# A change to a kernel

A Trainium2 kernel in raw Bass. Each change is traced through the code before it is run; then its result is given, and at the end why.

## The inputs

From the reference program:

~~~python
kernel_name = 'mk_early_fusion_d2_tok_img768_r4_163ef3'
~~~

The reference program's inputs, by name, type and shape:

~~~text
x: float32 [2, 32, 128, 128]
txt: float32 [2, 77, 192]
L0_tok_conv_w: float32 [128, 32, 8, 8]
L0_tok_conv_b: float32 [128]
L0_tok_ln1_g: float32 [2, 128]
L0_tok_ln1_b: float32 [2, 128]
L0_tok_qkv_w: float32 [2, 128, 1536]
L0_tok_out_w: float32 [2, 512, 128]
L0_tok_out_b: float32 [2, 128]
L0_tok_ln2_g: float32 [2, 128]
L0_tok_ln2_b: float32 [2, 128]
L0_tok_ff1_w: float32 [2, 128, 512]
L0_tok_ff1_b: float32 [2, 512]
L0_tok_ff2_w: float32 [2, 512, 128]
L0_tok_ff2_b: float32 [2, 128]
L0_tok_lnf_g: float32 [128]
L0_tok_lnf_b: float32 [128]
L0_tok_head_w: float32 [128, 192]
L0_tok_head_b: float32 [192]
L0_attn_W_qkv: float32 [576, 192]
L0_attn_b_qkv: float32 [576]
L0_ffn_ln1_g: float32 [192]
L0_ffn_ln1_b: float32 [192]
L0_ffn_qkv_w: float32 [576, 192]
L0_ffn_proj_w: float32 [192, 192]
L0_ffn_proj_b: float32 [192]
L0_ffn_ln2_g: float32 [192]
L0_ffn_ln2_b: float32 [192]
L0_ffn_gate_w: float32 [8, 192]
L0_ffn_gate_b: float32 [8]
L0_ffn_w1: float32 [8, 768, 192]
L0_ffn_b1: float32 [8, 768]
L0_ffn_w2: float32 [8, 192, 768]
L0_ffn_b2: float32 [8, 192]
L1_attn_Wq: float32 [192, 48]
L1_attn_Wkv: float32 [192, 384]
L1_attn_Wproj: float32 [192, 192]
L1_attn_bproj: float32 [192]
L1_ffn_v_w: float32 [192]
L1_ffn_v_b: float32 []
L1_ffn_gate_w: float32 [192, 8]
L1_ffn_gate_b: float32 [8]
L1_ffn_w1: float32 [8, 192, 768]
L1_ffn_b1: float32 [8, 768]
L1_ffn_w2: float32 [8, 768, 192]
L1_ffn_b2: float32 [8, 192]
L1_ffn_out_w: float32 [2, 192]
L1_ffn_out_b: float32 [192]
L1_ffn_bk_scale: float32 [192]
~~~

## The kernel

This version passes the check below. Parts that the changes do not touch are left out, as marked.

~~~python
import concourse.bass as bass
from concourse import mybir
from contextlib import ExitStack
F32 = mybir.dt.float32
F32R = mybir.dt.float32r
U32 = mybir.dt.uint32
ALU = mybir.AluOpType
ACT = mybir.ActivationFunctionType
AX = mybir.AxisListType
B = 2
TOK = 256
TXT = 77
N = TOK + TXT
NP = N + 1
# ... lines 15 to 20 left out
C = 192
CH = 96
ROWS = (128, 128, TXT)
NT = 3 * B
HEADS = 12
HD = 16
PAIRS = HEADS // 2
EXPERTS = 8
HID = 768
HC = HID // 128
# ... lines 31 to 37 left out
CL = 19
CN = 18
SL = CL * CN
CHAINS = 2 * B
# ... lines 42 to 48 stand in the diff
TURN = {tag: n for n, tag in enumerate(("ret", "proj", "att1"))}
X_TURN = {tag: n for n, tag in enumerate(("ln1", "ln2", "ffn1"))}
def fusion_kernel(nc, a, out):
    ctx = ExitStack()
    with ctx:
# ... lines 54 to 57 left out
        P = ctx.enter_context(nc.psum_tensor("P", [128, 8, 512], F32))
# ... lines 59 to 64 left out
        rows = sb("rows", [128, 7, C])
        tokrows = sb("tokrows", [128, 5, D])
        gate_rows = sb("gate_rows", [128, 3, EXPERTS])
# ... lines 68 to 71 left out
        b1s = sb("b1s", [128, 2, EXPERTS, HC])
        b1now = [sb(f"b1now{i}", [128, HC]) for i in range(2)]
        b2s = sb("b2s", [32 + EXPERTS, 2, C])
        gmask = sb("gmask", [CH, HG, HD1])
        outw_rows = sb("outw_rows", [B, 2, B, C])
        yn = sb("yn", [128, NT, C + 64])
        ynt = yn[:, 0:4, 0:D]
# ... lines 79 to 93 left out
        raw1 = [sb(f"raw1_{i}", [128, 2, HID]) for i in range(2)]
        raw2 = [sb(f"raw2_{i}", [128, HC, C]) for i in range(2)]
# ... lines 96 to 99 left out
        wgate = sb("wgate", [128, 2, 2 * EXPERTS + 4 * CHAINS])
# ... lines 101 to 105 left out
        def place(name, parts, *shape, dt=F32, col=None):
            if col is not None:
                cursor[0] = col
            t = nc.alloc_sbuf_tensor_at(name, [parts, *shape], dt, offset=base + 4 * cursor[0])
            size = 1
            for n in shape:
                size *= n
            cursor[0] += (size + 7) // 8 * 8
            assert cursor[0] <= ARENA
            return t[(slice(None),) * (1 + len(shape))]
# ... lines 116 to 130 left out
        qT = place("qT", 128, 4, 512)
        bd = place("bd", 128, B, 4, 128)
        tok_end = cursor[0]
        hid_hi = [place(f"hid_hi{b}", 128, HC, NP, dt=F32R, col=0 if b == 0 else None) for b in range(B)]
# ... lines 135 to 145 stand in the diff
        x_lo = place("x_lo", 128, 2, COLS, dt=F32R)
        shared = cursor[0]
        qkT = place("qkT", CH, 4, COLS, col=0)
        sT = place("sT", 128, B * 3, N)
# ... lines 150 to 173 left out
        selr = place("selr", HEADS, HEADS, 128, dt=F32R, col=max(tok_end, cursor[0]))
        selw = place("selw", HEADS, HEADS, 128)
        wva = place("wva", 128, 2, C, col=cursor[0] - HEADS * 128)
        wpa = place("wpa", CH, 2, C)
# ... lines 178 to 184 stand in the diff
        smap = place("smap", CHAINS, CN, 2, 2, 2, 2)
        sy = place("sy", CHAINS, CN, 2, 2)
        ssum = place("ssum", CHAINS, 24)
        snorm = place("snorm", CHAINS, 6, CN)
# ... lines 189 to 193 left out
        gf = place("gf", B, 2, N)
# ... lines 195 to 198 left out
        S = {}
        def s(name):
            if name not in S:
                S[name] = sem(name)
            return S[name]
# ... lines 204 to 206 left out
        def layernorm_stats(dve, tag, src):
            tiles = LN_TILES[tag]
            for t in tiles:
                nc.vector.bn_stats(stats[:, t, :], src[:, t, :]).then_inc(s("ln_stats"), 1)
            dve.wait_ge(s("ln_stats"), LN_BASE[tag] + len(tiles))
            for t in tiles:
                nc.vector.bn_aggr(mv[:, t, :], stats[:, t, :]).then_inc(s("ln_mean"), 1)
        def layernorm_apply(dve, tag, dst, src):
            tiles = LN_TILES[tag]
            dve.wait_ge(s("ln_mean"), LN_BASE[tag] + len(tiles))
            dve.wait_ge(s("ln_rstd"), LN_ORDER[tag] + 1)
            for t in tiles:
                if tag in ("ln1", "ln2_0", "ln2_1", "ffn1"):
                    nc.vector.tensor_scalar(dst[:, t, C:], src[:, t, 128:C], mv[:, t, 0:1], rstd[:, t:t + 1], ALU.subtract, ALU.mult)
                nc.vector.tensor_scalar(dst[:, t, 0:src.shape[-1]], src[:, t, :], mv[:, t, 0:1], rstd[:, t:t + 1],
                                        ALU.subtract, ALU.mult).then_inc(s("ln_norm"), 1)
        def layernorm(dve, tag, dst, src):
            layernorm_stats(dve, tag, src)
            layernorm_apply(dve, tag, dst, src)
        def prstd(pool, tag):
            tiles = LN_TILES[tag]
            t = slice(tiles[0], tiles[-1] + 1)
            pool.wait_ge(s("ln_mean"), LN_BASE[tag] + len(tiles))
# ... lines 230 to 232 left out
        def reshuffled(u, quarter):
# ... lines 234 to 236 left out
            m = (first + skip - quarter) // 4
            part = slice(32 * quarter, 32 * quarter + 32)
            return mixed[part, b, m:m + n], P[part, 4 + u % 4, skip:skip + 4 * (n - 1) + 1:4]
# ... lines 240 to 247 stand in the diff
                                                   yn[0:r, i, k * CH:(k + 1) * CH], ident[0:r, 0:r])
                last.then_inc(s("turned"), 1)
        def aevacuate(act, tag, images=range(B)):
            for b in images:
                act.wait_ge(s("turned"), B * TURN[tag] + b + 1)
                for k in range(2):
                    nc.scalar.activation(tT[:, k, b * NP:b * NP + N], P[0:CH, turn_banks(tag, b) + k, 0:N], ACT.Copy)\
                        .then_inc(s("turned_out"), 1)
        def turn_banks(tag, b):
            return 4 if (tag, b) == ("proj", 1) else 2 * b
# ... lines 258 to 261 left out
        def xevacuate(act, tag, b, banks, cols):
            for k in range(2):
                src = P[:, banks + k, 0:N]
                for dst, sem_ in ((xf, "xf"), (x_hi, "x_hi")):
                    dst = dst[:, k, b * NP:b * NP + N]
                    if cols is None:
                        last = nc.scalar.activation(dst, src, ACT.Copy)
                    else:
                        last = nc.scalar.activation(dst, src, ACT.Identity, bias=mcols[:, cols + 2 + k:cols + 3 + k],
                                                    scale=mcols[:, cols + k:cols + k + 1])
                    last.then_inc(s(sem_), 1)
        def xlo(dve, tag, b):
# ... lines 274 to 276 left out
            cols = slice(b * NP, (b + 1) * NP)
            nc.vector.tensor_tensor(x_lo[:, :, cols], xf[:, :, cols], x_hi[:, :, cols].bitcast(F32), ALU.subtract)\
                .then_inc(s("x_lo"), 1)
        def xturn(pe, tag, tiles, bank):
            for n, i in enumerate(tiles):
                pe.wait_ge(s("ln_norm"), LN_BASE[tag] + LN_TILES[tag].index(i) + 1)
                r = ROWS[i % 3]
# ... lines 284 to 286 left out
        def spectral(pool):
            count = [0]
            g = nc.gpsimd
            def step(ins):
                count[0] += 1
                ins.then_inc(s("spec_step"), 1)
            def link(ins):
                step(ins)
                pool.wait_ge(s("spec_step"), count[0])
# ... lines 296 to 318 left out
            for zo in range(2):
                for zi in range(2):
                    scale = snorm[:, 4 if (zo, zi) == (0, 1) else 3]
                    dst = smap[:, :, :, zo, :, zi].rearrange("p n r w -> p r w n")
# ... lines 323 to 353 left out
            lo, hi = sE[:, rows_, 0], sE[:, rows_, 1]
# ... lines 355 to 373 left out
            g.tensor_scalar(gf, gf, 10.0, -10.0, ALU.min, ALU.max).then_inc(s("feats_ready"), 1)
# ... lines 375 to 379 left out
        def gelu(act, moe, e, par, b, c):
            m = f"m{moe}"
            unit, pair = (2 * e + b) * HC + c, (2 * e + b) * (HC // 2) + c // 2
            act.wait_ge(s(m + "_h1"), unit + 1)
            if c % 2 == 0 and not (isinstance(e, int) and pair < 3):
# ... lines 385 to 388 left out
        def hidden_bias(act, moe, e, par):
            nc.scalar.activation(b1now[par][:, :], b1s[:, moe, bass.ds(e, 1), :], ACT.Copy).then_inc(s(f"m{moe}_b1"), 1)
            act.wait_ge(s(f"m{moe}_b1"), e + 1)
        def moe_act(act, moe):
            m = f"m{moe}"
            if moe == 1:
                for b in range(B):
                    act.wait_ge(s("x_turned"), B * X_TURN["ffn1"] + b + 1)
                    xevacuate(act, "ffn1", b, 2 * b, None)
# ... lines 398 to 400 left out
                for c in range(HC):
                    gelu(act, moe, 0, 0, 0, c)
            weights_hi(act, moe, 1, 1)
            for c in range(HC):
                gelu(act, moe, 0, 0, 1, c)
            act.wait_ge(s(m + "_cwT"), 1)
            for b in range(B):
                part = slice(32 * b, 32 * b + EXPERTS)
                nc.scalar.activation(cwT[part, 0:N], P[part, 7, 0:N], ACT.Copy).then_inc(s(m + "_cwT_out"), 1)
            def expert(e, par, last):
                hidden_bias(act, moe, e, par)
# ... lines 412 to 440 stand in the diff
            bank, first = LOGIT_BANKS[moe][b], 24 * b
            dve.wait_ge(s(m + "_logits"), b + 1)
            dve.wait_ge(s("pads_zeroed"), 4)
            full = P[:, bank, first:first + 16].rearrange("p (t e) -> p t e", e=EXPERTS)
            v.tensor_tensor(lg[:, 3 * b:3 * b + 2, :], full, gate_rows[:, moe, :].unsqueeze(1).broadcast_to([128, 2, EXPERTS]), ALU.add)\
# ... lines 446 to 449 left out
            if moe == 0:
                for i in IMAGE[b]:
                    step(v.max(m8[:, i, :], lg[:, i, :]))
                settle()
                v.tensor_tensor(gtmp[:, t], m8[:, t, 1], m8[:, t, 0], ALU.subtract).then_inc(s(m + "_gate_in"), 1)
            else:
                step(v.tensor_reduce(gtmp[:, t], lg[:, t, :], AX.X, ALU.max))
                settle()
                v.tensor_tensor(lg[:, t, :], lg[:, t, :], gtmp[:, t].unsqueeze(2).broadcast_to([128, 3, 8]), ALU.subtract)\
                    .then_inc(s(m + "_gate_in"), 1)
        def gate_weights(dve, moe, b, step, settle):
            v, m = nc.vector, f"m{moe}"
            t = slice(3 * b, 3 * b + 3)
            wide = lambda ap: ap.broadcast_to([128, 3, EXPERTS])
            if moe == 1:
                dve.wait_ge(s(m + "_gate_exp"), b + 1)
                step(v.tensor_reduce(gtmp[:, t], lg[:, t, :], AX.X, ALU.add))
                settle()
                step(v.reciprocal(gtmp[:, t], gtmp[:, t]))
                settle()
                step(v.tensor_tensor(lg[:, t, :], lg[:, t, :], wide(gtmp[:, t].unsqueeze(2)), ALU.mult))
                settle()
                for i in IMAGE[b]:
                    step(v.max(m8[:, i, :], lg[:, i, :]))
                settle()
            for i in IMAGE[b]:
                step(v.max_index(i8[:, i, :], m8[:, i, :], lg[:, i, :]))
            settle()
            step(v.tensor_copy(idf[:, t, :], i8[:, t, 0:2]))
            if moe == 0:
                dve.wait_ge(s(m + "_gate_exp"), b + 1)
                step(v.tensor_scalar(s01[:, t, 0], gtmp[:, t], 1.0, None, ALU.add))
                settle()
                step(v.reciprocal(s01[:, t, 0], s01[:, t, 0]))
                settle()
                step(v.tensor_tensor(s01[:, t, 1], s01[:, t, 0], gtmp[:, t], ALU.mult))
            else:
                step(v.tensor_tensor(gtmp[:, t], m8[:, t, 0], m8[:, t, 1], ALU.add))
                settle()
                step(v.reciprocal(gtmp[:, t], gtmp[:, t]))
                settle()
                step(v.tensor_tensor(s01[:, t, :], m8[:, t, 0:2], gtmp[:, t].unsqueeze(2).broadcast_to([128, 3, 2]), ALU.mult))
            numbers = wide(gate_rows[:, 2, :].unsqueeze(1))
            step(v.tensor_tensor(cwA[:, t, :], numbers, wide(idf[:, t, 0:1]), ALU.is_equal))
            step(v.tensor_tensor(cw[:, t, 0:EXPERTS], numbers, wide(idf[:, t, 1:2]), ALU.is_equal))
            settle()
            step(v.tensor_tensor(cwA[:, t, :], cwA[:, t, :], wide(s01[:, t, 0:1]), ALU.mult))
            step(v.tensor_tensor(cw[:, t, 0:EXPERTS], cw[:, t, 0:EXPERTS], wide(s01[:, t, 1:2]), ALU.mult))
            settle()
            v.tensor_tensor(cw[:, t, 0:EXPERTS], cw[:, t, 0:EXPERTS], cwA[:, t, :], ALU.add).then_inc(s(m + "_cw"), 1)
        def hidden_parts(dve, moe, e, b, q):
            m = f"m{moe}"
            pair = (2 * e + b) * (HC // 2) + q
            src, dst_hi = gelus[:, q, :, 0:N], hid_hi[b][:, 2 * q:2 * q + 2, 0:N]
            dve.wait_ge(s(m + "_gelu"), 2 * pair + 2)
            nc.vector.tensor_copy(dst_hi, src).then_inc(s(m + "_hid_hi"), 1)
# ... lines 506 to 512 stand in the diff
                for j in range(3):
                    i, r, n = b * 3 + j, ROWS[j], 6 * e + 3 * b + j
                    dve.wait_ge(s(m + "_y"), n + 1)
# ... lines 516 to 540 stand in the diff
                hidden_parts(dve, moe, 0, 1, q)
            dve.wait_ge(s(m + "_acc"), 3)
# ... lines 543 to 555 stand in the diff
            return 4 + i if isinstance(e, int) and e == 0 and i < 3 else 4 + (6 * par + i + 2) % 4
        def hidden(pe, moe, e, par, b, chunks=range(HC)):
# ... lines 558 to 564 stand in the diff
                    pe.wait_ge(s(m + "_gelu"), unit - 3)
                f = slice(c * 128, (c + 1) * 128)
                terms = ((w1a_hi, x_hi, 0), (w1a_hi, x_lo, 0), (w1a_lo, x_hi, 0), (w1b, x_hi, 1), (w1b, x_lo, 1))
                for n, (w, x_, k) in enumerate(terms):
                    last = nc.tensor.matmul(P[:, (6 * b + c) % 4, 0:NP], w[par][:, f], x_[:, k, cols], start=(n == 0), stop=(n == 4))
                last.then_inc(s(m + "_h1"), 1)
        def gate_logits(pe, moe, b):
            pe.wait_ge(s("xf"), 2 * B * X_TURN["ffn1" if moe else "ln2"] + 2 * (b + 1))
            for i in IMAGE[b]:
                r = ROWS[i % 3]
                for p, k in ((slice(0, 128), 0), (slice(0, 64), 1)):
                    last = nc.tensor.matmul(P[0:r, LOGIT_BANKS[moe][b], i * 8:i * 8 + 8], xf[p, k, col(i):col(i) + r],
                                            wgate[p, k, 8 * moe:8 * moe + 8], start=(k == 0), stop=(k == 1))
            last.then_inc(s(f"m{moe}_logits"), 1)
        def moe_tensor(pe, moe):
# ... lines 580 to 585 stand in the diff
                    if not (isinstance(e, int) and n < 3):
                        pe.wait_ge(s(m + "_acc"), n + 3)
                    tok = slice(j * 128, j * 128 + r)
# ... lines 589 to 597 stand in the diff
                outputs(e - 1, 1 - par, 1)
                hidden(pe, moe, e, par, 1)
                outputs(e, par, 0)
            if moe == 0:
                outputs(0, 0, 0)
                pe.wait_ge(s("m0_gelu"), 4)
                xturn(pe, "ln2_1", IMAGE[1], 2)
# ... lines 605 to 608 left out
            pe.wait_ge(s("x_lo"), B * (X_TURN["ffn1" if moe else "ln2"] + 1))
            pe.wait_ge(s("x_hi"), 2 * B * (X_TURN["ffn1" if moe else "ln2"] + 1))
            hidden(pe, moe, 0, 0, 1)
            pe.wait_ge(s(m + "_cw"), B)
            for i in range(NT):
                r, b = ROWS[i % 3], i // 3
                last = mm(P[32 * b:32 * b + 32, 7, (i % 3) * 128:(i % 3) * 128 + r], cw[0:r, i, :], ident[0:r, 0:r],
# ... lines 616 to 619 left out
            for i in range(NT):
                r, part = ROWS[i % 3], slice(32 * (i // 3), 32 * (i // 3) + EXPERTS)
                if i >= 1:
                    pe.wait_ge(s(m + "_acc"), i)
                mm(P[0:r, 4 + (i + 3) % 4, 0:C], cwT[part, (i % 3) * 128:(i % 3) * 128 + r], b2s[part, moe, :], start=True, stop=True)\
                    .then_inc(s(m + "_b2"), 1)
            outputs(0, 0, 1)
            hidden(pe, moe, 1, 1, 1)
            outputs(1, 1, 0)
# ... lines 629 to 634 stand in the diff
            pat = a["patches"].rearrange("(c p) n -> p c n", p=128)
            cwv = a["conv_w"].rearrange("(c p) n -> p c n", p=128)
            for g in range(4):
                sp.dma_start(convw[:, 4 * g:4 * g + 4, :], cwv[:, 4 * g:4 * g + 4, :]).then_inc(s(f"patches_in{g}"), 16)
                sp.dma_start(patches[:, 4 * g:4 * g + 4, :], pat[:, 4 * g:4 * g + 4, :]).then_inc(s(f"patches_in{g}"), 16)
            for n, (dst, name, pat_) in enumerate([
# ... lines 641 to 643 left out
                src = a[name].rearrange(pat_, **kw)
                if n in (1, 3):
                    for l in range(LAYERS):
                        sp.dma_start(dst[:, l, :, :], src[:, l, :, :]).then_inc(s("tok_weights_in"), 16)
                else:
                    sp.dma_start(dst, src).then_inc(s("tok_weights_in"), 16)
# ... lines 650 to 653 left out
            for m in range(2):
                dst = wq_raw[:, :, m * PAIRS * 128:(m + 1) * PAIRS * 128]
                for part, k, src in ((slice(0, 128), 0, slice(0, 128)), (slice(0, 64), 1, slice(128, C)), (slice(64, 128), 1, slice(128, C))):
                    sp.dma_start(dst[part, k, :], a["qk_w"][m, src]).then_inc(s("qk_weights_in"), 16)
# ... lines 658 to 660 left out
            for dst, name in ((wpa, "proj_w"), (w1q, "q1_w"), (w1kv, "kv1_w")):
                sp.dma_start(dst[:, :, :], a[name].rearrange("(k p) n -> p k n", p=CH)).then_inc(s("attention_weights_in"), 16)
            sp.dma_start(w1p[:, :, :], a["proj1_w"]).then_inc(s("attention_weights_in"), 16)
            for moe in range(2):
                for e in range(EXPERTS):
                    par, turn = e % 2, moe * EXPERTS + e
                    if turn >= 2:
                        sp.wait_ge(s("w_lo"), 3 * (turn - 1))
                    w1v = a["w1"][moe, e]
                    for dst, src in ((raw1[par][:, 0, :], w1v[0:128]), (raw1[par][0:64, 1, :], w1v[128:C]),
                                     (raw1[par][64:128, 1, :], w1v[128:C]),
                                     (raw2[par][:, :, :], a["w2"][moe, e].rearrange("(k p) n -> p k n", p=128))):
                        sp.dma_start(dst, src).then_inc(s(f"w_in{par}"), 16)
            ov = out
            for b in range(B):
                for j in range(3):
                    sp.wait_ge(s("out_ready"), b * 3 + j + 1)
                    sp.dma_start(ov[b, j * 128:j * 128 + ROWS[j], :], h[0:ROWS[j], b * 3 + j, :]).then_inc(s("out_stored"), 16)
            sp.wait_ge(s("out_stored"), 16 * NT)
        @block.gpsimd
        def _(pool):
# ... lines 682 to 686 left out
            nc.gpsimd.memset(yn[:, :, :], 0.0).then_inc(s("yn_zeroed"), 1)
# ... lines 688 to 692 left out
            for l in range(LAYERS):
                prstd(pool, f"t{l}ln1")
                prstd(pool, f"t{l}ln2")
            prstd(pool, "tlnf")
            prstd(pool, "ret")
# ... lines 698 to 705 left out
            nc.gpsimd.tensor_tensor(wq_lo, wq_raw[:, 0, :], wq_hi.bitcast(F32), ALU.subtract).then_inc(s("wq_lo"), 1)
            pool.wait_ge(s("wq_hi"), 2)
            pool.wait_ge(s("wq_lo"), 1)
            nc.gpsimd.tensor_tensor(wq_b[64:128], wq_raw[64:128, 1, :], wq_b[64:128].bitcast(F32), ALU.subtract)\
                .then_inc(s("wq_lo"), 1)
            pool.wait_ge(s("wq_lo"), 2)
            prstd(pool, "ffn0")
            prstd(pool, "ln1")
            pool.wait_ge(s("ret_o"), NT)
# ... lines 715 to 722 stand in the diff
        def _(act):
            one = lambda x: x.rearrange("(o n) -> o n", o=1)
            for dst, src in ((ident[:, :], a["ident"]), (tokrows[:, :, :], a["tok_rows"].partition_broadcast(128)),
                             (tokcols[:, :], a["tok_cols"]), (ff1b[:, :], a["ff1_b"]), (chcols[:, :], a["ch_cols"]),
                             (signs[:, :], a["signs"]), (mcols[:, :], a["mix_cols"]), (selw[:, :, :], a["sel"]), (rows[:, :, :], a["rows"].partition_broadcast(128)),
                             (gate_rows[:, :, :], a["gate_rows"].partition_broadcast(128)),
                             (b1s[:, :, :, :], a["b1"]), (b2s[0:EXPERTS, :, :], a["b2"].rearrange("m e c -> e m c")),
                             (b2s[32:32 + EXPERTS, :, :], a["b2"].rearrange("m e c -> e m c"))):
                act.dma_start(dst, src).then_inc(s("consts_in"), 16)
            act.dma_start(gmask[:, :, :], a["gmask"]).then_inc(s("late_in"), 16)
            act.dma_start(outw_rows[:, :, :, :], a["outw_rows"]).then_inc(s("late_in"), 16)
# ... lines 734 to 737 left out
            for l in range(LAYERS):
                t = f"t{l}"
                act.wait_ge(s("tok_turned"), 2 * l + 1)
                nc.scalar.activation(yT[:, :], P[:, 0, :], ACT.Identity, bias=tokcols[:, 4 * l + 1:4 * l + 2],
                                     scale=tokcols[:, 4 * l:4 * l + 1]).then_inc(s("tok_y"), 1)
# ... lines 743 to 750 left out
                for q in range(4):
                    act.wait_ge(s("tok_v"), 4 * l + q + 1)
                    nc.scalar.activation(vt[:, q, :], P[:, q, :], ACT.Copy).then_inc(s("tok_vout"), 1)
                for q in range(4):
                    act.wait_ge(s("tok_kturned"), 4 * l + q + 1)
                    nc.scalar.activation(kt[:, :, q * 128:(q + 1) * 128], P[:, 4 + q, :].rearrange("p (t c) -> p t c", t=4),
                                         ACT.Copy).then_inc(s("tok_kt"), 1)
                for q in range(4):
                    act.wait_ge(s("tok_qturned"), 4 * l + q + 1)
                    nc.scalar.activation(qT[:, :, q * 128:(q + 1) * 128], P[:, q, :].rearrange("p (c n) -> p c n", c=4),
                                         ACT.Copy).then_inc(s("tok_qT"), 1)
                act.wait_ge(s("tok_turned"), 2 * l + 2)
                nc.scalar.activation(yT[:, :], P[:, 0, :], ACT.Identity, bias=tokcols[:, 4 * l + 3:4 * l + 4],
                                     scale=tokcols[:, 4 * l + 2:4 * l + 3]).then_inc(s("tok_y"), 1)
# ... lines 765 to 769 left out
            nc.scalar.activation(yT[:, :], P[:, 0, :], ACT.Identity, bias=tokcols[:, 9:10],
                                 scale=tokcols[:, 8:9]).then_inc(s("tok_y"), 1)
# ... lines 772 to 784 left out
            def q_high(u):
                act.wait_ge(s("q_stack"), u + 1)
                nc.scalar.activation(qst[u // PAIRS][:, u % PAIRS, :], P[:, stack_bank(u), 0:NP], ACT.Identity,
                                     scale=signs[:, 0:1]).then_inc(s("q_hi"), 1)
            def k_high(u):
# ... lines 790 to 792 left out
                nc.scalar.activation(khi[:, u % 2, :], P[:, stack_bank(u) + 1, 0:NP], ACT.Copy).then_inc(s("k_hi"), 1)
            def max_out(b):
                act.wait_ge(s("att_maxT"), b + 1)
                nc.scalar.activation(mxT[:, b, 0:N], P[0:HEADS, 7 if b == 0 else 0, 0:N], ACT.Copy).then_inc(s("att_max_out"), 1)
                nc.scalar.activation(mxT[:, b, N:NP], ident[0:HEADS, 127:128], ACT.Copy).then_inc(s("att_max_out"), 1)
# ... lines 798 to 809 left out
            for b in range(B):
                if b == 1:
                    max_out(1)
                for t in range(3 * HEADS):
# ... lines 814 to 830 left out
                    if t % 12 == 11:
# ... lines 832 to 835 left out
                        nc.scalar.activation(ao[:, grp % 3, :], P[:, 6, 0:N], ACT.Copy).then_inc(s("att_ao"), 1)
# ... lines 837 to 848 left out
            for b in range(B):
                act.wait_ge(s("q1"), b + 1)
                nc.scalar.activation(q1T[:, b * NP:b * NP + N], P[0:64, 4 + b, 0:N], ACT.Copy).then_inc(s("q1_out"), 1)
            for i in range(NT):
                act.wait_ge(s("kv1"), i + 1)
                r = ROWS[i % 3]
                nc.scalar.activation(kv[0:r, i, :], P[0:r, i % 4, 0:2 * C], ACT.Copy).then_inc(s("kv1_out"), 1)
            act.wait_ge(s("ctx_sub"), 1)
            nc.scalar.activation(cc[:, :, :], cc[:, :, :], ACT.Exp, scale=float(HD1) ** -0.5).then_inc(s("ctx_exp"), 1)
            for u in range(0, 2 * HG * G1, 2):
                act.wait_ge(s("heads1"), u + 1)
                for quarter in range(4):
                    dst, src = reshuffled(u, quarter)
# ... lines 862 to 865 left out
        def _(dve):
            count = [0]
            def step(ins):
                count[0] += 1
                ins.then_inc(s("dve_step"), 1)
            def settle():
                dve.wait_ge(s("dve_step"), count[0])
            def link(ins):
                step(ins)
                settle()
# ... lines 876 to 881 left out
            for l in range(LAYERS):
                t = f"t{l}"
                layernorm(dve, t + "ln1", ynt, xt)
                for q in range(4):
                    dve.wait_ge(s("tok_k"), 4 * l + q + 1)
                    link(v.tensor_reduce(kmax[:, q, :], P[:, 4 + q, :].rearrange("p (b n) -> p b n", b=B), AX.X, ALU.max))
                    v.tensor_scalar(kmax[:, q, :], kmax[:, q, :], -1.0, None, ALU.mult).then_inc(s("tok_kmax"), 1)
# ... lines 889 to 916 left out
                for b in range(B):
                    dve.wait_ge(s("tok_w2"), 2 * l + b + 1)
                    v.tensor_tensor(w2[:, b, :, :], P[:, 6 + b, :].rearrange("p (q d) -> p q d", q=4),
                                    ksum[:, :, b].unsqueeze(2).broadcast_to([128, 4, D]), ALU.mult).then_inc(s("tok_w2_out"), 1)
# ... lines 921 to 936 left out
            for i in range(NT):
                dve.wait_ge(s("ret_v"), i + 1)
                r = ROWS[i % 3]
                v.tensor_tensor(vtok[0:r, i, :], P[0:r, i % 4, 0:C], rows[0:r, 1, :], ALU.add).then_inc(s("ret_v_out"), 1)
# ... lines 941 to 955 left out
            dve.wait_ge(s("ln_norm"), LN_BASE["ffn0"] + NT)
            dve.wait_ge(s("turned"), B * TURN["ret"] + B)
# ... lines 958 to 960 left out
            dve.wait_ge(s("ln_norm"), LN_BASE["ln1"] + NT)
            v.tensor_tensor(x2[:, :, :], x2[:, :, :], rows[:, 2, :].unsqueeze(1).broadcast_to([128, NT, C]), ALU.add)\
                .then_inc(s("proj_bias"), 1)
            def low(u):
                dve.wait_ge(s("q_hi"), u + 1)
                dst, bank = qst[u // PAIRS], stack_bank(u)
                for z in range(2):
                    r = slice(32 + 64 * z, 64 + 64 * z)
                    v.scalar_tensor_tensor(dst[r, u % PAIRS, :], P[r, bank, 0:NP], signs[r, 0:1], dst[r, u % PAIRS, :].bitcast(F32),
                                           ALU.mult, ALU.subtract).then_inc(s("q_lo"), 1)
                dve.wait_ge(s("k_hi"), u + 1)
                v.scalar_tensor_tensor(kst[u // PAIRS][:, u % PAIRS, :], P[:, bank + 1, 0:NP], signs[:, 1:2],
                                       khi[:, u % 2, :].bitcast(F32), ALU.mult, ALU.subtract).then_inc(s("k_lo"), 1)
# ... lines 974 to 979 left out
            def normalise(grp):
# ... lines 981 to 983 left out
                for i in range(3):
                    v.reciprocal(rden[0:ROWS[i], i, :], o[i][:, :, HD]).then_inc(s("att_inverse"), 1)
                for i in range(3):
                    r = ROWS[i]
                    dve.wait_ge(s("att_inverse"), grp * 3 + i + 1)
                    v.tensor_tensor(yn[0:r, b * 3 + i, g * 64:(g + 1) * 64].rearrange("p (h e) -> p h e", e=HD), o[i][:, :, 0:HD],
                                    rden[0:r, i, :].unsqueeze(2).broadcast_to([r, 4, HD]), ALU.mult).then_inc(s("att_o"), 1)
            def add_projected(b):
                for i in IMAGE[b]:
                    dve.wait_ge(s("att_proj"), i + 1)
                    r = ROWS[i % 3]
                    v.tensor_tensor(x2[0:r, i, :], x2[0:r, i, :], P[0:r, PROJ_BANKS[i], 0:C], ALU.add)\
# ... lines 996 to 1008 left out
            layernorm_stats(dve, "ln2_0", x2)
            normalise(3)
            layernorm_apply(dve, "ln2_0", yn, x2)
            xlo(dve, "ln2", 0)
            gate_scores(dve, 0, 0, step, settle)
            normalise(4)
            gate_weights(dve, 0, 0, step, settle)
            normalise(5)
            hidden_parts(dve, 0, 0, 0, 0)
            add_projected(1)
            dve.wait_ge(s("att_proj_out"), NT)
            layernorm_stats(dve, "ln2_1", x2)
            hidden_parts(dve, 0, 0, 0, 1)
            layernorm_apply(dve, "ln2_1", yn, x2)
            hidden_parts(dve, 0, 0, 0, 2)
# ... lines 1024 to 1035 stand in the diff
            for g in range(4):
                link(v.tensor_tensor(cm[:, g, :, :], P[0:CH, 4 + g, 0:CH].rearrange("p (h e) -> p h e", e=HD1), gmask[:, :, :], ALU.mult))
            link(v.tensor_reduce(cc[:, :, :], cm[:, :, :, :].rearrange("p g h e -> p g e h"), AX.X, ALU.add))
            link(v.tensor_reduce(c1[:, :], cc[:, :, :], AX.X, ALU.max))
            v.tensor_tensor(cc[:, :, :], cc[:, :, :], c1[:, :].unsqueeze(2).broadcast_to([CH, 4, HD1]), ALU.subtract)\
# ... lines 1041 to 1044 left out
            v.tensor_tensor(at[:, :, 0:HD1], cc[:, :, :], c1[:, :].unsqueeze(2).broadcast_to([CH, 4, HD1]), ALU.mult)\
# ... lines 1046 to 1048 left out
            for b in range(B):
                v.tensor_copy(atT[:, b, :, :, 0:HD1], P[0:64, b, 0:CH].rearrange("p (h o d) -> p h o d", h=HG, o=1)
                              .broadcast_to([64, HG, 4, HD1])).then_inc(s("at_spread"), 1)
            for u in range(1, 2 * HG * G1, 2):
                dve.wait_ge(s("heads1"), u + 1)
                for quarter in range(4):
                    dst, src = reshuffled(u, quarter)
                    last = v.tensor_copy(dst, src)
                last.then_inc(s("heads1_odd"), 1)
# ... lines 1058 to 1068 stand in the diff
            for b in range(B):
                xlo(dve, "ffn1", b)
            for b in range(B):
                gate_scores(dve, 1, b, step, settle)
            for q in range(HC // 2):
# ... lines 1074 to 1086 stand in the diff
            for g in range(4):
                pe.wait_ge(s(f"patches_in{g}"), 32)
                for t in range(4):
                    for c in range(4 * g, 4 * g + 4):
                        last = mm(P[:, t, 0:D], patches[:, c, t * 128:(t + 1) * 128], convw[:, c, :],
# ... lines 1092 to 1096 left out
            def turn4(tag):
                for t in range(4):
                    pe.wait_ge(s("ln_norm"), LN_BASE[tag] + t + 1)
                    last = nc.tensor.transpose(P[:, 0, t * 128:(t + 1) * 128], ynt[:, t, :], ident[:, :])
                last.then_inc(s("tok_turned"), 1)
            for l in range(LAYERS):
                t = f"t{l}"
                turn4(t + "ln1")
                pe.wait_ge(s("tok_y"), 2 * l + 1)
                for q in range(4):
                    mm(P[:, 4 + q, :], wqkv[:, l, INNER + q * 128:INNER + (q + 1) * 128], yT[:, :], start=True, stop=True)\
                        .then_inc(s("tok_k"), 1)
                for q in range(4):
                    mm(P[:, q, :], yT[:, q * 128:(q + 1) * 128], wqkv[:, l, 0:INNER], start=True, stop=True)\
                        .then_inc(s("tok_q"), 1)
                for q in range(4):
                    pe.wait_ge(s("tok_qsub"), 4 * l + q + 1)
                    mm(P[:, q, :], yT[:, q * 128:(q + 1) * 128], wqkv[:, l, 2 * INNER:3 * INNER], start=True, stop=True)\
# ... lines 1115 to 1157 left out
            for i in range(4):
                mm(P[:, 4 + i, 0:C], yT[:, i * 128:(i + 1) * 128], whead[:, :], start=True, stop=True).then_inc(s("head"), 1)
            pe.wait_ge(s("weights_in"), 16 * 2)
            ttranspose(pe, "ret")
            pe.wait_ge(s("turned_out"), 2 * B * TURN["ret"] + 2 * B)
# ... lines 1163 to 1231 left out
            def score_turned(u):
# ... lines 1233 to 1239 left out
                mm(P[0:r, 4 + u % 2, 0:NP], selr[:, hh, 0:r], mxT[:, b, :], start=False, stop=True).then_inc(s("att_scoresT"), 1)
# ... lines 1241 to 1257 left out
            def project(b):
                pe.wait_ge(s("turned_out"), 2 * B * TURN["proj"] + 2 * (b + 1))
# ... lines 1260 to 1330 left out
            pe.wait_ge(s("turned_out"), 2 * B * TURN["att1"] + 2 * B)
# ... lines 1332 to 1355 left out
            for u in range(2 * HG * G1):
# ... lines 1357 to 1359 left out
                mm(P[:, 4 + u % 4, 0:N], atT[32 * g:32 * g + 32, b, hh, :, :].rearrange("p q d -> p (q d)"),
# ... lines 1361 to 1363 left out
            for i in range(NT):
                r = ROWS[i % 3]
                if i >= 4:
                    pe.wait_ge(s("att1_o_out"), i - 3)
                first = (i % 3) * 256
                for half in range(2):
                    last = mm(P[0:r, i % 4, 0:C], mixed[:, i // 3, first + half:first + half + 2 * r - 1:2], w1p[:, half, :],
                              start=(half == 0), stop=(half == 1))
                last.then_inc(s("att1_o"), 1)
            for b in range(B):
                xturn(pe, "ffn1", IMAGE[b], 2 * b)
            for b in range(B):
                gate_logits(pe, 1, b)
            for chain in range(CHAINS):
                for p, k in ((slice(0, 128), 0), (slice(0, 64), 1)):
                    seq = xf[p, k, chain % B * NP:chain % B * NP + N]
                    last = mm(P[0:CHAINS, 6, 0:N], wgate[p, k, 16 + 4 * chain:20 + 4 * chain], seq[:, ::-1] if chain >= B else seq,
                              start=(chain == 0 and k == 0), stop=(chain == CHAINS - 1 and k == 1))
            last.then_inc(s("spec_v"), 1)
            pe.wait_ge(s("x_lo"), B * X_TURN["ffn1"] + 1)
# ... lines 1384 to 1398 stand in the diff
    from concourse.bass_utils import run_bass_kernel_spmd as run
    x = {k: np.asarray(v) for k, v in inputs.items()}
    f = np.float32
# ... lines 1402 to 1407 left out
    bc = lambda v_: np.broadcast_to(v_, (C,))
    heads = x["L0_ffn_qkv_w"][:2 * C].reshape(2, HEADS, 1, HD, C)
    qk = np.broadcast_to(heads, (2, HEADS, 4, HD, C)).reshape(2, HEADS * 4 * HD, C)
# ... lines 1411 to 1418 left out
    arrays = {
# ... lines 1420 to 1429 left out
        "b1": T(np.stack([x["L0_ffn_b1"], x["L1_ffn_b1"]]).reshape(2, EXPERTS, HC, 128), (3, 0, 1, 2)),
        "b2": np.stack([x["L0_ffn_b2"], x["L1_ffn_b2"]]),
        "txt": x["txt"],
        "rows": np.stack([x["L0_tok_head_b"], x["L0_attn_b_qkv"][2 * C:], x["L0_ffn_proj_b"], x["L1_attn_bproj"],
# ... lines 1434 to 1457 left out
~~~

## The check

Each version is built for the chip and then run in the instruction-level simulator with its race detector on. The run must end, and the outputs must be finite and agree with the reference within bounds. A version can fail by a data race, a semaphore race, a deadlock, NaN or inf, wrong values, a read of memory that it has not written, or a refusal by the build. The simulator fills memory that was never written with NaN and refuses most reads of bytes that still belong to an earlier tile.

## Change 1, to the kernel above

~~~diff
--- before.py
+++ after.py
@@ -42,7 +42,7 @@
 ARENA = 35840
 ALL, TOKENIZER, IMAGE = tuple(range(NT)), tuple(range(4)), ((0, 1, 2), (3, 4, 5))
 LN_TAGS = [("t0ln1", TOKENIZER), ("t0ln2", TOKENIZER), ("t1ln1", TOKENIZER), ("t1ln2", TOKENIZER), ("tlnf", TOKENIZER),
-           ("ret", ALL), ("ffn0", ALL), ("ln1", ALL), ("ln2_0", IMAGE[0]), ("ln2_1", IMAGE[1]), ("att1", ALL), ("ffn1", ALL)]
+           ("ret", ALL), ("ffn0", ALL), ("ln1", ALL), ("ln2_0", IMAGE[0]), ("ln2_1", IMAGE[1]), ("att1_0", IMAGE[0]), ("att1_1", IMAGE[1]), ("ffn1", ALL)]
 LN_TILES = dict(LN_TAGS)
 LN_ORDER = {tag: n for n, (tag, _) in enumerate(LN_TAGS)}
 LN_BASE = {tag: sum(len(tiles) for _, tiles in LN_TAGS[:n]) for n, (tag, _) in enumerate(LN_TAGS)}
@@ -135,11 +135,11 @@
         hid_lo = [place(f"hid_lo{b}", 128, HC, NP, dt=F32R) for b in range(B)]
         gelus = place("gelus", 128, 3, 2, NP)
         weights_col = cursor[0]
-        w1a_hi, w1a_lo, w1b, w2_hi, w2_lo = [], [], [], [], []
+        w1a_hi, w1a_lo, w1b, w2_parts = [], [], [], []
         for i in range(2):
             expert_col = cursor[0]
             for parts, n, sh in ((w1a_hi, "w1a_hi", [HID]), (w1a_lo, "w1a_lo", [HID]), (w1b, "w1b", [HID]),
-                                 (w2_hi, "w2_hi", [HC, C]), (w2_lo, "w2_lo", [HC, C])):
+                                 (w2_parts, "w2_parts", [HC, 2, C])):
                 parts.append(place(f"{n}{i}", 128, *sh, dt=F32R))
         xf = place("xf", 128, 2, COLS)
         x_hi = place("x_hi", 128, 2, COLS, dt=F32R)
@@ -178,7 +178,8 @@
         w1q = place("w1q", CH, 2, 64)
         w1kv = place("w1kv", CH, 2, 2 * C)
         w1p = place("w1p", 128, 2, C)
-        x2 = place("x2", 128, NT, C)
+        sums = place("sums", 128, NT, 2, C)
+        x2 = sums[:, :, 0, :]
         sa = place("sa", CHAINS, SL, col=shared)
         sE = place("sE", CHAINS, CL + 2, 2, 2, CN)
         sprod = place("sprod", CHAINS, 2, 2, CN)
@@ -240,8 +241,10 @@
         def ttranspose(pe, tag, images=range(B)):
             for b in images:
                 for i in IMAGE[b]:
-                    if tag != "proj":
+                    if tag == "ret":
                         pe.wait_ge(s("ln_norm"), LN_BASE[tag] + i + 1)
+                    elif tag == "att1":
+                        pe.wait_ge(s("ln_norm"), LN_BASE["att1_0"] + i + 1)
                     r = ROWS[i % 3]
                     for k in range(2):
                         last = nc.tensor.transpose(P[0:CH, turn_banks(tag, b) + k, (i % 3) * 128:(i % 3) * 128 + r],
@@ -412,29 +415,29 @@
                 for b in range(B):
                     for c in range(HC):
                         gelu(act, moe, e, par, b, c)
-                    if b == 0 and not last:
+                    if not last:
                         act.wait_ge(s(m + "_y"), 6 * e)
-                        weights_hi(act, moe, e + 1, 1 - par)
+                        weights_hi(act, moe, e + 1, 1 - par, (2,) if b else (0, 1))
             expert(1, 1, False)
             with act.Fori(1, EXPERTS // 2 - 1) as i:
                 for par in range(2):
                     expert(i * 2 + par, par, False)
             expert(EXPERTS - 2, 0, False)
             expert(EXPERTS - 1, 1, True)
-        def weights_hi(act, moe, e, par):
+        def weights_hi(act, moe, e, par, which=(0, 1, 2)):
             act.wait_ge(s(f"w_in{par}"), ((e // 2 if isinstance(e, int) else (e - par) // 2) + 1 + moe * (EXPERTS // 2)) * 64)
-            for dst, src in ((w1a_hi[par][:, :], raw1[par][:, 0, :]), (w1b[par][:, :], raw1[par][:, 1, :]),
-                             (w2_hi[par][:, :, :], raw2[par][:, :, :])):
-                nc.scalar.activation(dst, src, ACT.Copy).then_inc(s("w_hi"), 1)
-        def weights_lo(dve, moe, e, par):
-            v = nc.vector
-            base_ = 3 * (moe * EXPERTS + e)
-            for n, (dst, src, hi) in enumerate((
-                    (w1a_lo[par][:, :], raw1[par][:, 0, :], w1a_hi[par][:, :]),
-                    (w1b[par][64:128, :], raw1[par][64:128, 1, :], w1b[par][64:128, :]),
-                    (w2_lo[par][:, :, :], raw2[par][:, :, :], w2_hi[par][:, :, :]))):
-                dve.wait_ge(s("w_hi"), base_ + n + 1)
-                v.tensor_tensor(dst, src, hi.bitcast(F32), ALU.subtract).then_inc(s("w_lo"), 1)
+            pairs = ((w1a_hi[par][:, :], raw1[par][:, 0, :]), (w1b[par][:, :], raw1[par][:, 1, :]),
+                     (w2_parts[par][:, :, 0, :], raw2[par][:, :, :]))
+            for n in which:
+                nc.scalar.activation(*pairs[n], ACT.Copy).then_inc(s("w_hi"), 1)
+        def weights_lo(dve, moe, e, par, which=(0, 1, 2)):
+            triples = ((w1a_lo[par][:, :], raw1[par][:, 0, :], w1a_hi[par][:, :]),
+                       (w1b[par][64:128, :], raw1[par][64:128, 1, :], w1b[par][64:128, :]),
+                       (w2_parts[par][:, :, 1, :], raw2[par][:, :, :], w2_parts[par][:, :, 0, :]))
+            for n in which:
+                dst, src, hi = triples[n]
+                dve.wait_ge(s("w_hi"), 3 * (moe * EXPERTS + e) + n + 1)
+                nc.vector.tensor_tensor(dst, src, hi.bitcast(F32), ALU.subtract).then_inc(s("w_lo"), 1)
         def gate_scores(dve, moe, b, step, settle):
             v, m = nc.vector, f"m{moe}"
             t = slice(3 * b, 3 * b + 3)
@@ -506,7 +509,7 @@
             dve.wait_ge(s(m + "_hid_hi"), pair + 1)
             nc.vector.tensor_tensor(hid_lo[b][:, 2 * q:2 * q + 2, 0:N], src, dst_hi.bitcast(F32), ALU.subtract)\
                 .then_inc(s(m + "_hid_lo"), 1)
-        def moe_vector(dve, moe, acc):
+        def moe_vector(dve, moe, before_last):
             v = nc.vector
             m = f"m{moe}"
             def add_up(e, par, b):
@@ -516,25 +519,29 @@
                     if not (isinstance(e, int) and n < 3):
                         dve.wait_ge(s(m + "_acc"), n + 4 if isinstance(e, int) and n < 6 else n + 1)
                     scale = cw[0:r, i, e:e + 1] if isinstance(e, int) else cw[0:r, i, bass.ds(e, 1)]
-                    v.scalar_tensor_tensor(acc[0:r, i, :], P[0:r, output_bank(e, par, i), 0:C], scale, acc[0:r, i, :],
+                    both = sums[0:r, i, :, :]
+                    v.scalar_tensor_tensor(both, P[0:r, output_bank(e, par, i), 0:2 * C].rearrange("p (z c) -> p z c", z=2), scale, both,
                                            ALU.mult, ALU.add).then_inc(s(m + "_acc"), 1)
             def expert(e, par, last):
                 for b in range(B):
                     if moe == 1 and isinstance(e, int) and (e, b) == (EXPERTS - 2, 0):
                         dve.wait_ge(s("spec_square"), 1)
                         v.reciprocal(spec_inverses, spec_squares).then_inc(s("spec_inverse"), 1)
-                    if moe == 1 and isinstance(e, int) and (e, b) == (EXPERTS - 1, 1):
+                    for q in range(HC // 2):
+                        hidden_parts(dve, moe, e, b, q)
+                    if moe == 1 and isinstance(e, int) and (e, b) == (EXPERTS - 1, 0):
                         dve.wait_ge(s("spec_square"), 2)
                         v.reciprocal(gt[:, 0], gt[:, 2]).then_inc(s("spec_inverse"), 1)
-                    for q in range(HC // 2):
-                        hidden_parts(dve, moe, e, b, q)
                     if b == 1:
+                        if not last:
+                            weights_lo(dve, moe, e + 1, 1 - par, (2,))
                         add_up(e, par, 0)
                     else:
                         add_up(e - 1, 1 - par, 1)
                         if not last:
-                            weights_lo(dve, moe, e + 1, 1 - par)
+                            weights_lo(dve, moe, e + 1, 1 - par, (0, 1))
             dve.wait_ge(s(m + "_cw"), 1)
+            dve.wait_ge(s("sums_zeroed"), moe + 1)
             add_up(0, 0, 0)
             weights_lo(dve, moe, 1, 1)
             for q in range(HC // 2):
@@ -543,13 +550,15 @@
             for i in range(NT):
                 r = ROWS[i % 3]
                 dve.wait_ge(s(m + "_b2"), i + 1)
-                v.tensor_tensor(acc[0:r, i, :], acc[0:r, i, :], P[0:r, 4 + (i + 3) % 4, 0:C], ALU.add).then_inc(s(m + "_acc"), 1)
+                v.tensor_tensor(x2[0:r, i, :], x2[0:r, i, :], P[0:r, 4 + (i + 3) % 4, 0:C], ALU.add).then_inc(s(m + "_acc"), 1)
             expert(1, 1, False)
             with dve.Fori(1, EXPERTS // 2 - 1) as i2:
                 for par in range(2):
                     expert(i2 * 2 + par, par, False)
             expert(EXPERTS - 2, 0, False)
             expert(EXPERTS - 1, 1, True)
+            dve.wait_ge(s(m + "_acc"), NT * (EXPERTS + 1) - 3)
+            before_last()
             add_up(EXPERTS - 1, 1, 1)
             dve.wait_ge(s(m + "_acc"), NT * (EXPERTS + 1))
         def output_bank(e, par, i):
@@ -558,7 +567,7 @@
             m = f"m{moe}"
             cols = slice(b * NP, (b + 1) * NP)
             if b == 0:
-                pe.wait_ge(s("w_lo"), 3 * (moe * EXPERTS + e + 1))
+                pe.wait_ge(s("w_lo"), 3 * (moe * EXPERTS + e) + 2)
             for c in chunks:
                 unit = (2 * e + b) * HC + c
                 if not (isinstance(e, int) and unit < 4):
@@ -580,6 +589,8 @@
             mm = nc.tensor.matmul
             m = f"m{moe}"
             def outputs(e, par, b):
+                if b == 0:
+                    pe.wait_ge(s("w_lo"), 3 * (moe * EXPERTS + e + 1))
                 for j in range(3):
                     r = ROWS[j]
                     n = (2 * e + b) * 3 + j
@@ -589,9 +600,13 @@
                     for c in range(HC):
                         if j == 0 and c % 2 == 0:
                             pe.wait_ge(s(m + "_hid_lo"), (2 * e + b) * (HC // 2) + c // 2 + 1)
-                        for q, (hid, w) in enumerate(((hid_hi, w2_hi), (hid_hi, w2_lo), (hid_lo, w2_hi))):
-                            last = mm(P[0:r, output_bank(e, par, 3 * b + j), 0:C], hid[b][:, c, tok], w[par][:, c, :],
-                                      start=(c == 0 and q == 0), stop=(c == HC - 1 and q == 2))
+                        products = [(hid_hi, 2 * C), (hid_lo, C)]
+                        if c == HC - 1:
+                            products.reverse()
+                        for hid, n_cols in products:
+                            last = mm(P[0:r, output_bank(e, par, 3 * b + j), 0:n_cols], hid[b][:, c, tok],
+                                      w2_parts[par][:, c, :, :].rearrange("p z c -> p (z c)")[:, 0:n_cols],
+                                      start=(c == 0 and hid is hid_hi), stop=(c == HC - 1 and hid is hid_hi))
                     last.then_inc(s(m + "_y"), 1)
             def expert(e, par):
                 hidden(pe, moe, e, par, 0)
@@ -629,6 +644,15 @@
             with pe.Fori(1, EXPERTS // 2) as e2:
                 for par in range(2):
                     expert(e2 * 2 + par, par)
+            if moe == 1:
+                pe.wait_ge(s("feats_ready"), 1)
+                pe.wait_ge(s("m1_gelu"), 2 * EXPERTS * HC)
+                for i in range(NT):
+                    r = ROWS[i % 3]
+                    for z in range(2):
+                        last = mm(P[0:r, i // 2, i % 2 * C:(i % 2 + 1) * C], gf[:, z, (i % 3) * 128:(i % 3) * 128 + r],
+                                  outw_rows[:, z, i // 3, :], start=(z == 0), stop=(z == 1))
+                    last.then_inc(s("spec_o"), 1)
             outputs(EXPERTS - 1, 1, 1)
         @block.sync
         def _(sp):
@@ -715,8 +739,12 @@
             nc.gpsimd.memset(vaug, 0.0).then_inc(s("vaug_zeroed"), 1)
             pool.wait_ge(s("vaug_zeroed"), 1)
             nc.gpsimd.memset(vaug[:, :, :, HD:HD + 1], 1.0).then_inc(s("vaug_ones"), 1)
-            for tag in ("ln2_0", "ln2_1", "att1", "ffn1"):
+            nc.gpsimd.memset(sums[:, :, 1, :], 0.0).then_inc(s("sums_zeroed"), 1)
+            for tag in ("ln2_0", "ln2_1", "att1_0", "att1_1", "ffn1"):
                 prstd(pool, tag)
+                if tag == "att1_1":
+                    pool.wait_ge(s("mixed_in"), B)
+                    nc.gpsimd.memset(sums[:, :, 1, :], 0.0).then_inc(s("sums_zeroed"), 1)
             nc.gpsimd.memset(sa[:, N:SL], 0.0).then_inc(s("sa_zeroed"), 1)
             spectral(pool)
         @block.scalar
@@ -1024,12 +1052,20 @@
             xlo(dve, "ln2", 1)
             gate_scores(dve, 0, 1, step, settle)
             gate_weights(dve, 0, 1, step, settle)
-            moe_vector(dve, 0, x2)
-            for i in range(NT):
-                r = ROWS[i % 3]
-                link(v.tensor_tensor(h[0:r, i, :], h[0:r, i, :], x2[0:r, i, :], ALU.add))
-            layernorm(dve, "att1", yn, h)
+            def mixed_in(b):
+                t = slice(3 * b, 3 * b + 3)
+                link(v.tensor_tensor(h[:, t, :], h[:, t, :], sums[:, t, 0, :], ALU.add))
+                v.tensor_tensor(h[:, t, :], h[:, t, :], sums[:, t, 1, :], ALU.add).then_inc(s("mixed_in"), 1)
+                dve.wait_ge(s("mixed_in"), b + 1)
+            def first_image_on():
+                mixed_in(0)
+                layernorm(dve, "att1_0", yn, h)
+            moe_vector(dve, 0, first_image_on)
+            mixed_in(1)
+            layernorm(dve, "att1_1", yn, h)
             weights_lo(dve, 1, 0, 0)
+            dve.wait_ge(s("ln_norm"), LN_BASE["att1_1"] + 3)
+            link(v.tensor_tensor(h[:, :, :], h[:, :, :], rows[:, 3, :].unsqueeze(1).broadcast_to([128, NT, C]), ALU.add))
             dve.wait_ge(s("late_in"), 32)
             dve.wait_ge(s("ctx1"), 4)
             link(v.memset(at[:, :, :], 0.0))
@@ -1058,11 +1094,10 @@
             for i in range(NT):
                 dve.wait_ge(s("att1_o"), i + 1)
                 r = ROWS[i % 3]
-                v.tensor_tensor(h[0:r, i, :], h[0:r, i, :], P[0:r, i % 4, 0:C], ALU.add).then_inc(s("att1_o_out"), 1)
-                dve.wait_ge(s("att1_o_out"), i + 1)
-                link(v.tensor_tensor(h[0:r, i, :], h[0:r, i, :], rows[0:r, 3, :], ALU.add))
+                v.tensor_tensor(x2[0:r, i, :], h[0:r, i, :], P[0:r, i % 4, 0:C], ALU.add).then_inc(s("att1_o_out"), 1)
+            dve.wait_ge(s("att1_o_out"), NT)
             dve.wait_ge(s("turned"), B * TURN["att1"] + B)
-            layernorm(dve, "ffn1", yn, h)
+            layernorm(dve, "ffn1", yn, x2)
             dve.wait_ge(s("sa_zeroed"), 1)
             dve.wait_ge(s("spec_v"), 1)
             v.tensor_scalar(sa[:, 0:N], P[0:CHAINS, 6, 0:N], rows[0:CHAINS, 6, 0:1], None, ALU.add).then_inc(s("sa_ready"), 1)
@@ -1074,13 +1109,26 @@
                 hidden_parts(dve, 1, 0, 0, q)
             for b in range(B):
                 gate_weights(dve, 1, b, step, settle)
-            moe_vector(dve, 1, h)
-            for i in range(NT):
-                r = ROWS[i % 3]
-                dve.wait_ge(s("spec_o"), i + 1)
-                link(v.tensor_tensor(x2[0:r, i, :], P[0:r, i % 4, 0:C], rows[0:r, 4, :], ALU.add))
-                link(v.tensor_tensor(x2[0:r, i, :], x2[0:r, i, :], rows[0:r, 5, :], ALU.mult))
-                v.tensor_tensor(h[0:r, i, :], h[0:r, i, :], x2[0:r, i, :], ALU.add).then_inc(s("out_ready"), 1)
+            def spectral_in():
+                for i in range(NT):
+                    r = ROWS[i % 3]
+                    dve.wait_ge(s("spec_o"), i + 1)
+                    step(v.tensor_tensor(yn[0:r, i, 0:C], P[0:r, i // 2, i % 2 * C:(i % 2 + 1) * C], rows[0:r, 5, :], ALU.mult))
+                settle()
+                finish(0)
+            def finish(b):
+                for i in IMAGE[b]:
+                    r = ROWS[i % 3]
+                    step(v.tensor_tensor(yn[0:r, i, 0:C], yn[0:r, i, 0:C], sums[0:r, i, 1, :], ALU.add))
+                settle()
+                for i in IMAGE[b]:
+                    r = ROWS[i % 3]
+                    v.tensor_tensor(h[0:r, i, :], yn[0:r, i, 0:C], x2[0:r, i, :], ALU.add).then_inc(s("out_ready"), 1)
+            dve.wait_ge(s("ln_norm"), LN_BASE["ffn1"] + NT)
+            link(v.tensor_tensor(rows[:, 4, :], rows[:, 4, :], rows[:, 5, :], ALU.mult))
+            link(v.tensor_tensor(x2[:, :, :], x2[:, :, :], rows[:, 4, :].unsqueeze(1).broadcast_to([128, NT, C]), ALU.add))
+            moe_vector(dve, 1, spectral_in)
+            finish(1)
         @block.tensor
         def _(pe):
             mm = nc.tensor.matmul
@@ -1384,15 +1432,6 @@
             pe.wait_ge(s("x_hi"), 2 * B * (X_TURN["ffn1"] + 1))
             hidden(pe, 1, 0, 0, 0)
             moe_tensor(pe, 1)
-            for i in range(NT):
-                r = ROWS[i % 3]
-                pe.wait_ge(s("feats_ready"), 1)
-                if i >= 4:
-                    pe.wait_ge(s("out_ready"), i - 3)
-                for z in range(2):
-                    last = mm(P[0:r, i % 4, 0:C], gf[:, z, (i % 3) * 128:(i % 3) * 128 + r], outw_rows[:, z, i // 3, :],
-                              start=(z == 0), stop=(z == 1))
-                last.then_inc(s("spec_o"), 1)
 def kernel(**inputs):
     import numpy as np
     import concourse.bacc as bacc
~~~

### Trace

1. Hunks in order.
- LN_TAGS: "att1" splits into "att1_0" and "att1_1".
- `w2_hi` and `w2_lo` merge into `w2_parts` [128,6,2,192].
- `x2` becomes `sums[:, :, 0, :]`; `sums` is [128,6,2,192].
- `ttranspose` waits on `ln_norm` from the att1_0 base.
- ACT `expert` and `weights_hi`, DVE `weights_lo`: pieces (0,1) at b=0, piece 2 at b=1; `w_hi`, `w_lo`.
- `add_up` accumulates 384 columns into `sums`; a reciprocal moves; `sums_zeroed` wait; `before_last` hook.
- PE `hidden` waits `w_lo` 3·turn+2; `outputs` waits 3·(turn+1), with two products per chunk.
- The spectral output matmuls move into `moe_tensor`, banks 0 to 2.
- Pool: two memsets of `sums[:, :, 1, :]`, new `prstd` tags.
- DVE: `mixed_in`, `first_image_on`, bias moves, `spectral_in`, `finish`.
- The old PE tail goes, with its `feats_ready` and `out_ready` waits.

2. Layernorm counts. Bases: five tokenizer tags give 20, ret 20, ffn0 26, ln1 32, ln2_0 38, ln2_1 41, att1_0 44, att1_1 47, ffn1 50. The wait 44+i+1 runs from 45 to 50 and covers both halves. Pool and DVE take the tags in the same order. Uses of `LN_BASE["att1"]` or a literal `ln_rstd` count could only be in left-out lines.

3. Space. `w2_parts` is 2304 columns, equal to 2×1152. `sums` adds 1152 columns (4608 bytes) and `assert cursor[0] <= ARENA` applies. The chain starts at `max(tok_end, cursor[0])`, whose terms are left out, so no total can be formed. `x2` lived through MoE 0 beside the expert buffers, so the added columns lie above them. `sa` restarts at `col=shared`, below. An overlap of the spectral chain with `sums` cannot be shown from printed lines.

4. Does the first memset of `sums[:, :, 1, :]` have an ordered place? It follows `pool.wait_ge(s("ret_o"), NT)` and the `vaug` memsets, and writes only half 1. DVE reads it after `sums_zeroed` ≥ 1. The second follows `mixed_in` ≥ 2, both increments sitting on the last readers of half 1. DVE waits `sums_zeroed` ≥ 2 before MoE 1's `add_up(0,0,0)`. The second increment depends, through `mixed_in`, on DVE having passed the first wait, so neither wait is ambiguous.

5. Are rows 77 to 127 written for the new full-partition reads? `mixed_in` reads `h[:, t, :]` and `sums[:, t, 0, :]` on 128 partitions. `layernorm_stats` already reads `src[:, t, :]` of `h` and `x2` in full, and `x2[:, :, :]` is read at "proj_bias". Half 1 is fully memset. All three are written.

6. Accumulation flags. At c=0, `hid_hi` has start=True over 384 columns, then `hid_lo` adds into 0:192. At c=5 the order reverses and `hid_hi` carries stop. The Trainium skill, "PSUM — Partial Sum Buffer", says a starting matmul clears the bank's bits and sets those it writes, so every later product adds. Columns 0:192 hold hi·hi + lo·hi and 192:384 hold hi·lo, the same three terms as before. 384 fits one bank. `cwT` in bank 7 is written only after `outputs(0,0,0)`, which uses banks 4 to 6.

7. Weight semaphores. `w_hi` still increments in order 0,1,2 per turn, so 3·turn+n+1 holds. ACT writes `w1a_hi[1-par]` after `_y` ≥ 6e, which follows `hidden(e-1, 1)` on PE, and `w2_parts[1-par]` after the same count, which ends `outputs(e-1, 1)`. SP's wait 3·(turn−1) still covers all three reads of turn−2.

8. Is there a cycle? For e=1, PE runs `hidden(1,1)` then `outputs(1,1,0)`, needing `w_lo` ≥ 6, given by the whole `weights_lo(dve, moe, 1, 1)`. For e=2, `hidden(2,0)` needs 8, given in DVE's `expert(1)` at b=0. `outputs(2,0,0)` needs 9, given at b=1 after ACT's piece 2, which follows gelu(1,1) and needs only `_y` ≥ 6. DVE then does `add_up(1,0)`, needing `_y` 7 to 9, issued before `hidden(2,0)`. For e=6, piece 2 of expert 7 gives 24, which `outputs(7,0)` needs. Nothing waits backwards.

9. `before_last`. `_acc` totals 48+6 = 54. The wait for 51 covers everything but the last `add_up`, which writes tiles 3 to 5 while `mixed_in(0)` reads tiles 0 to 2. `layernorm("att1_0")` needs Pool's `prstd`, which is next in Pool's queue. `yn` tiles 0 to 2 were last read by the "ln2_0" transposes, upstream of `_y`. PE's `outputs(7,1,1)` waits for `_acc` n+3 with n=45, 46, 47, that is 48 to 50, all met before the hook.

10. Spectral matmuls in banks 0 to 2. `m1_gelu` ≥ 2·8·6 = 96 means every gelu read of banks 0 to 3 is complete. Tile 0 is bank 0 columns 0:192, tile 1 bank 0 columns 192:384, and so on to tile 5 in bank 2. Tile 1's start clears tile 0's bits but not its data, and tile 0's group is already finished, so the values are right.

11. Does DVE read a bank while PE writes it? DVE: `dve.wait_ge(s("spec_o"), i + 1)`, then reads `P[0:r, i // 2, i % 2 * C:...]`. PE increments `spec_o` once per tile and has no wait between tiles. At i=0 the wait is met at 1 and DVE reads bank 0, partitions 0:128, while PE may be writing tile 1 into bank 0, partitions 0:128. At i=2 DVE reads bank 1, partitions 0:77, after `spec_o` ≥ 3, while tile 3 writes bank 1, partitions 0:128. At i=4 it reads bank 2 after 5, while tile 5 writes partitions 0:77. DVE's earlier wait, `_acc` ≥ 51, traces through `_y` 45 only to `outputs(7,0)`, which PE issues before the spectral block. The same PSUM page of the Trainium skill says two engines on one bank and quadrant collide even at disjoint columns, and that guarding goes by bank. The old tail used bank `i % 4` with an `out_ready` wait, one tile per bank at a time. No line orders the even tile's read against the odd tile's write.

12. The moved reciprocal waits `spec_square` ≥ 2 at (7,0). The first reciprocal is at (6,0); its producer is left out. `feats_ready` then precedes PE's block, with no printed cycle.

13. Values. (P + rows4)·rows5 becomes P·rows5 in `yn` plus rows4·rows5 added to `x2` after `ln_norm` ≥ 56, with `link`. That add is issued after the gate code and settles before MoE 1's first `add_up`. `rows[3]` enters `h` after `ln_norm` ≥ 50. `finish(1)` follows `_acc` ≥ 54. Before `finish` writes it, `h` is last read at `att1_o_out`. The sums agree with the old ones.

14. Weighing. Space (step 3) is undecided and the growth is modest. Counts, flags and values close. The unordered PE write and DVE read of banks 0, 1 and 2 (step 11) exist on every schedule, as no semaphore covers them. If the detector tracked only bytes, or only real overlap in time, the run could pass. The forecast is a PSUM bank conflict in `spectral_in`.

Verdict before the run: it fails with a data race (chance of passing: 35 in 100).

### Result

The version failed with a data race.

~~~text
PsumBankConflict: PSUM bank conflict (core 0): DVE READ(P) and the earlier PE WRITE(P) both use PSUM bank 0, partitions 0-31, and nothing orders them: the earlier instruction is PE instruction #3070 and engine DVE is only synchronized with PE instructions through #3068.
Prior Instruction I-7019 :  PE Matmult out=[dt.float32@P_set+192:[[4096, 128], [1, 192]]] in=[dt.float32@outw_rows_set+384:[[768, 2], [1, 192]], dt.float32@gf_126_set+461:[[666, 2], [1, 128]]] start_tensor_calc=False stop_tensor_calc=True tile_size=(32, 128) tile_position=(0, 0)  update:S[spec_o]++1
Current Instruction I-4048 : DVE TensorTensor wait:S[spec_o]>=1 out=[dt.float32@yn_set:[[1536, 128], [1, 192]]] in=[dt.float32@P_set:[[4096, 128], [1, 192]], dt.float32@rows_set+960:[[1344, 128], [1, 192]]] op=AluOpType.mult  update:S[dve_step]++1
~~~

## Trying a fix

Step 11 holds. Tile 1's stopping matmul (`P_set+192`, PE instruction #3070) writes bank 0, while DVE's tile 0 read waits only for `spec_o` ≥ 1, PE through #3068. The read must wait for both tiles of a bank: `spec_o` ≥ 2, 4 and 6.

~~~diff
--- before.py
+++ after.py
@@ -1113,5 +1113,5 @@
                 for i in range(NT):
                     r = ROWS[i % 3]
-                    dve.wait_ge(s("spec_o"), i + 1)
+                    dve.wait_ge(s("spec_o"), i // 2 * 2 + 2)
                     step(v.tensor_tensor(yn[0:r, i, 0:C], P[0:r, i // 2, i % 2 * C:(i % 2 + 1) * C], rows[0:r, 5, :], ALU.mult))
                 settle()
~~~

Each read of banks 0 to 2 now follows the bank's odd tile, so no PE write of these banks stays unordered. The highest count, 6, is what NT = 6 increments give, and the PE block waits only on `feats_ready` and `m1_gelu`, both independent of `spectral_in`, so no cycle appears. The remaining risk is a second fault in `finish` or in the final values, which the stop at tile 0 hid. Chance of passing: 88 in 100.

The patched version passed the check.

The run confirms that waiting for both tiles of a bank closes the fault and that no second fault lay behind it in the simulator; the patched version was not run on a chip. The patch cures the fault. It gives up only the overlap of an even tile's read with the odd tile's matmuls, which was itself the conflict, and keeps the packing of two tiles into a bank.

## Why change 1 failed

The deciding rule is in the Trainium skill, "PSUM — Partial Sum Buffer": two engines on one bank and quadrant collide even at disjoint columns, so guarding goes by bank. Before the change each tile had bank `i % 4` to itself, and from i=4 the wait on `out_ready` held PE back until that bank's earlier tile had been read. By that page, a chip on which the two accesses overlap raises a collision error and can return wrong reads (not run).

The trace in hindsight. Step 11 decided it, and it named the same fault at i=2 and i=4, which the repair also covers (no message shows those two).

The recounted layernorm counts of step 2 (44, 47 and 50), the count 54 of step 9 and the count 96 of step 10 hold, as does the order of the add to `x2` in step 13.

Steps 2, 3 and 12 rested in part on left-out lines. The patched version differs from the failing one only in the wait, so the build accepts the space, the run ends and the values agree within bounds in the simulator. Step 14's doubt is settled: the detector tracks banks and ordering, not bytes alone.

To carry over. When a change packs several matmul outputs into one PSUM bank, check that every other engine's write into that bank and quadrant is ordered before the read or after it, not only the write of the columns that are read. Here nothing held the odd tile's matmuls back, so the reader's wait count had to cover them.
